# Residual graph convolution, five gated graph steps and a Tanh output layer

A Trainium2 kernel in raw Bass, and a series of changes to it. Each change is traced through the code, then its result is given.

The kernel runs five engine programs in one block, with explicit semaphores between them. After a first graph layer whose state is kept in `ST`, the middle loops run the gate groups and node updates: products in PSUM banks on the tensor engine, combined by the scalar and vector engines. At the end, `out1(b)` writes two products per block into banks 0 to 3, the scalar engine applies Tanh into `TT`, and `out2(b)` writes four 128-row products into the halves of two gate banks, incrementing `o2_ready` once per filled bank. The vector engine adds each gate bank to `x1o`, writes two tiles of `res` and increments `o2_dve`, and the sync engine stores four tiles after every second increment. `out2` also waits for `o2_dve` before it refills a gate bank.

## The inputs

The reference program's inputs, by name, type and shape:

~~~text
x: float32 [2048, 256]
adj: int32 [2048, 2048]
L0_gnn_W_self: float32 [256, 256]
L0_gnn_b_self: float32 [256]
L0_gnn_W_nb: float32 [256, 256]
L0_gnn_b_nb: float32 [256]
L0_gnn_W_comb: float32 [512, 256]
L0_gnn_b_comb: float32 [256]
L1_gnn_in_W: float32 [256, 256]
L1_gnn_in_b: float32 [256]
L1_gnn_out_W: float32 [256, 256]
L1_gnn_out_b: float32 [256]
L1_gnn_r_W: float32 [256, 768]
L1_gnn_r_b: float32 [256]
L1_gnn_z_W: float32 [256, 768]
L1_gnn_z_b: float32 [256]
L1_gnn_h_W: float32 [256, 768]
L1_gnn_h_b: float32 [256]
L1_gnn_o1_W: float32 [256, 256]
L1_gnn_o1_b: float32 [256]
L1_gnn_o2_W: float32 [256, 256]
L1_gnn_o2_b: float32 [256]
~~~

## The kernel

This version passes the check below. Parts that the changes do not touch are left out, as marked.

~~~python
import concourse.bass as bass
from concourse import mybir
from contextlib import ExitStack
FP32 = mybir.dt.float32
FP16 = mybir.dt.float16
BF16 = mybir.dt.bfloat16
INT32 = mybir.dt.int32
ALU = mybir.AluOpType
ACT = mybir.ActivationFunctionType
P = 128
N = 2048
D = 256
NT = N // P
FT = D // P
NB = 4
BN = N // NB
BT = BN // P
GATES = 3 * D
KG = 6
STEPS = 5
HALF = NT // 2
M1, M2, M3, M4, M5, M6, M7 = range(7)
PLAIN = (M1, M6, M5, M2, M7, M3, M4)
EARLY = (M1, M2, M6, M5, M7, M3, M4)
LATE = (M1, M5, M2, M6, M3, M7, M4)
GATE = (M1, M5, M6, M2, M7, M3, M4)
FIRST = -2
LOADS = (M1, M6, M5, M2, M7, M3, M4)
SLOTS = 6
PARTS, AT_U2, AT_U3 = 9, 3, 9
ORDER = (0, 2, 1, 3)
LEAVES = ("L11", "L22", "L12", "L21")
SCALE = 2.0 ** 11
EPS = 1e-5
RING = 3
LEAD = 3
C_ID, C_ONE, C_END = 0, P, 2 * P
STAGE_AT = [8, 13, 14]
H2_BANKS = [6, 6, 6, 4]
H2_AT = 12
HIGH_AT = [1, 4, 8]
LOW_AT = [2, 5, 9]
TURN_AT = [4, 7, 10, 12]
WARM = 10
def graph_net(nc, x, adj, w_in, w_out, wg_t, w0_t, w_comb, w_o, cols, b_comb, o2_b, consts, out):
    ctx = ExitStack()
    with ctx:
        def sb(name, shape, dt):
            return ctx.enter_context(nc.sbuf_tensor(name, shape, dt))
        def sem(name):
            return ctx.enter_context(nc.semaphore(name))
        fused_d = nc.dram_tensor("fused_d", [P, 4, GATES], FP32, kind="Internal").ap()
        x1_d = nc.dram_tensor("x1_d", [P, NT, D], FP32, kind="Internal").ap()
        quad_d = nc.dram_tensor("quad_d", [2, 2, 7, P, HALF, BN], FP16, kind="Internal").ap()
        KB = 1024
# ... lines 56 to 58 left out
        def at(name, offset, shape, dt):
            return nc.alloc_sbuf_tensor_at(name, shape, dt, offset=slab_at + offset)
        A = at("A", 0, [P, NB, NT, BN], FP16)
        AT = at("AT", 64 * KB, [P, NB, NT, BN], FP16)
        SN = at("SN", 128 * KB, [P, NT, 2, D], FP16)
        work = at("work", 144 * KB, [P, 16384], mybir.dt.uint8)
        WG = at("WG", 160 * KB, [P, KG, GATES], FP32)
        ST = at("ST", 178 * KB, [P, FT, N], FP32)
        H = at("H", 194 * KB, [P, FT, BN], FP32)
        DR = at("DR", 198 * KB, [P, N], FP16)
# ... lines 69 to 72 left out
        LF = at("LF", 32 * KB, [P, 7, HALF, 2, P], FP16)
# ... lines 74 to 83 left out
        XS = at("XS", 152 * KB, [P, 4, BN], FP32)
# ... lines 85 to 91 left out
        first_XS = at("first_XS", 120 * KB, [P, 4, BN], FP32)
        x1o = at("x1o", 96 * KB, [P, NT, D], FP32)
        res = at("res", 112 * KB, [P, NT, D], FP32)
        TT = at("TT", 0, [P, 2, 2, BN], FP32)
        wo = at("wo", 8 * KB, [P, 2, 2 * D], FP32)
# ... lines 97 to 99 left out
        col = sb("col", [P, 16], FP32)
        gcol = sb("gcol", [P, 2, 6], FP32)
        degA = sb("degA", [P, NT, 4], FP32)
        degT = sb("degT", [P, NT, NB], FP32)
# ... lines 104 to 136 left out
        bank = [ctx.enter_context(nc.psum_tensor(f"bank{i}", [P, 512], FP32)) for i in range(8)]
        gate_bank = bank[4:8]
        ld_c, ld_w0, ld_o = sem("ld_c"), sem("ld_w0"), sem("ld_o")
        ld_w = [sem(f"ld_w_{w}") for w in ("in", "out")]
        ld_x = [sem(f"ld_x{i}") for i in range(2)]
        ld_ring = [sem(f"ld_ring{i}") for i in range(RING)]
        st_fused, st_x1, st_out = sem("st_fused"), sem("st_x1"), sem("st_out")
        id16_ready = sem("id16_ready")
        left_ready = sem("left_ready")
# ... lines 146 to 166 left out
        deg_ready, deg_out = sem("deg_ready"), sem("deg_out")
        agg_done = sem("agg_done")
        pq_act, pq_dve = sem("pq_act"), sem("pq_dve")
        quads_out, sums_out = sem("quads_out"), [sem(f"sums_out{i}") for i in range(5)]
        quad_sum = sem("quad_sum")
        ld_slot = [sem(f"ld_slot{i}") for i in range(SLOTS)]
        ld_w7, w7_ready = sem("ld_w7"), sem("w7_ready")
        prod_ready = sem("prod_ready")
        prod_act, prod_dve = sem("prod_act"), sem("prod_dve")
        x_ready = sem("x_ready")
        part_ready, part_act, part_dve = sem("part_ready"), sem("part_act"), sem("part_dve")
        value_ready, squashed = sem("value_ready"), sem("squashed")
        rs2_ready, kept_ready = sem("rs2_ready"), sem("kept_ready")
        own_ready, reset_ready = sem("own_ready"), sem("reset_ready")
        late_sum = sem("late_sum")
        moved, node_ready = sem("moved"), sem("node_ready")
        leaf_ready, leaf_act, leaf_sum = sem("leaf_ready"), sem("leaf_act"), sem("leaf_sum")
        leaf_hi, leaf_lo = sem("leaf_hi"), sem("leaf_lo")
        o1_ready, o1_act, o2_ready, o2_dve = sem("o1_ready"), sem("o1_act"), sem("o2_ready"), sem("o2_dve")
        dve_chain = sem("dve_chain")
        block = ctx.enter_context(nc.Block())
        def quad(m, c, half):
            return m[:, c, :, :].rearrange("p (u h q) n -> p u h (q n)", u=2, h=2)[:, :, half, :]
        def half_banks(g):
            return bank[4 * (g % 2):4 * (g % 2) + 4]
        def x_of(n):
            return (X11, X12, X21, X22) if n >= 0 else first_X[n - FIRST]
        def xt_of(n):
            return (XT2, XT3, XT4) if n >= 0 else first_XT[n - FIRST]
        def xs_of(n):
            return XS if n >= 0 else first_XS
        def rt_of(n):
            return (RT2 if n >= 0 else first_RT2), RT3, RT4
        def bufs_of(n):
            return gate_buf if n >= 0 else first_gate
        def gate_place(n, j, op):
            return (LATE if n == FIRST + 1 and j == 0 else GATE).index(op)
        def place(n, x, op):
            return (EARLY if n % 2 == 0 and x == 0 else PLAIN).index(op)
        def act_place(n, x, what):
            return (("m1", "c11", "m5") if n % 2 == 0 and x == 0 else ("m1", "m5", "c11")).index(what)
        def leaf_tiles(p):
            return [(f, BT * (2 * p + h) + q) for f in range(2) for h in range(2) for q in range(BT)]
        @block.sync
        def _(sp):
# ... lines 212 to 256 left out
                sp.wait_ge(sums_out[2 + e], 16 * 2)
            sp.wait_ge(sums_out[4], 16 * 4)
            sp.wait_ge(agg_done, NB)
            for k in range(14 * 2 * (STEPS - 1)):
                n, y, i = k // 14, k // 7 % 2, k % 7
                if k == 3:
                    sp.wait_ge(part_ready, 7 * 5)
                if k == 4:
                    sp.wait_ge(node_ready, 8)
                if k >= SLOTS:
                    o = k - SLOTS
                    sp.wait_ge(prod_ready, 7 * (o // 7) + place(o // 14, o // 7 % 2, LOADS[o % 7]) + 1)
                sp.dma_start(slot[k % SLOTS][:, :, :], quad_d[y, n % 2, LOADS[i]]).then_inc(ld_slot[k % SLOTS], 16)
            sp.wait_ge(prod_ready, 7 * 4 * (STEPS - 1))
            sp.dma_start(wo[:, :, :], w_o.rearrange("(k p) n -> p k n", p=P)).then_inc(ld_o, 16)
            sp.dma_start(x1o[:, :, :], x1_d).then_inc(ld_o, 16)
            sp.dma_start(ob[:, :], o2_b.partition_broadcast(P)).then_inc(ld_o, 16)
            out_v = out.rearrange("(t p) d -> p t d", p=P)
            for b in range(NB):
                sp.wait_ge(o2_dve, 2 * (b + 1))
                sp.dma_start(out_v[:, BT * b:BT * b + BT, :], res[:, BT * b:BT * b + BT, :]).then_inc(st_out, 16)
            sp.wait_ge(st_out, 16 * NB)
        @block.gpsimd
        def _(pool):
            pool.wait_ge(ld_c, 48)
            for w in range(2):
                pool.wait_ge(ld_w[w], 32)
                for j in range(2):
                    nc.gpsimd.tensor_scalar(scaled[:, w, j, :], wgR[w][:, j, :], col[:, 2 * w + j:2 * w + j + 1], None,
                                            ALU.mult).then_inc(gsum, 1)
                pool.wait_ge(gsum, 3 * w + 2)
                nc.gpsimd.tensor_tensor(scaled[:, w, 0, :], scaled[:, w, 0, :], scaled[:, w, 1, :],
                                        ALU.add).then_inc(gsum, 1)
            pool.wait_ge(fused_out, 8)
            pool.dma_start(fused_d, fusedS).then_inc(st_fused, 16)
            for b in range(NB):
                pool.wait_ge(x1_ready, BT * (b + 1))
                pool.dma_start(x1_d[:, BT * b:BT * b + BT, :], xs[:, BT * b:BT * b + BT, :]).then_inc(st_x1, 16)
        @block.tensor
        def _(pe):
            ident = cst[:, C_ID:C_ID + P]
            def mm(o, l, r, start, stop, again=False):
                return pe.matmul(o, l, r, start=start, stop=stop, skip_group_check=again)
            pe.wait_ge(warm, 2)
            for e in range(WARM):
                mm(bank[7][:, :], idle16[:, 0:P], idle16[:, :], True, True)
            for e in range(4):
                w, f = e // 2, e % 2
# ... lines 305 to 308 left out
                for part, (lo, hi) in enumerate(((0, 512), (512, GATES))):
                    for j in range(2):
                        last = mm(bank[4 + 2 * (e % 2) + part][:, 0:hi - lo], ioR[:, w, j, f * P:f * P + P],
                                  wgR[w][:, j, lo:hi], j == 0, j == 1)
                    last.then_inc(fused_ready, 1)
            def turn_h(b):
                pe.wait_ge(h_ready, b + 1)
# ... lines 316 to 320 left out
                for f in range(FT):
                    for q in range(BT):
                        last = pe.transpose(bank[6 + f][:, q * P:q * P + P],
                                            h32[:, BT * b + q, f * P:f * P + P], ident)
                last.then_inc(hT_ready, 1)
            pe.wait_ge(ld_c, 48)
            pe.wait_ge(ld_w0, 32)
            for w in range(2):
                for i in range(2):
                    for j in range(2):
                        last = mm(bank[w][:, i * D:i * D + D], w0R[:, j, w * D + i * P:w * D + i * P + P],
                                  wcR[:, 2 * w + j, :], j == 0, j == 1)
            last.then_inc(w12_sum, 1)
            def biases():
                pe.wait_ge(left_ready, 1)
                pe.wait_ge(fused_out, 8)
                for j in range(4):
                    mm(bank[7][:, 0:D], L0[:, j, :], wcR[:, j, :], j == 0, False)
                mm(bank[7][:, 0:D], cst[0:1, C_ONE:C_ONE + P], b_combR[0:1, :], False, True)
                pe.wait_ge(gsum, 6)
                for w in range(2):
                    for t in range(6):
                        last = mm(bank[6][:, 6 * w + t:6 * w + t + 1], scaled[:, w, 0, t * P:t * P + P],
                                  cst[:, C_ONE:C_ONE + 1], True, True)
                last.then_inc(setup_done, 1)
            def turn_adj(i):
                b, m = i // NT, i % NT
# ... lines 348 to 357 left out
                for q in range(BT):
                    last = pe.transpose(o[:, q * P:q * P + P], A[:, m // BT, BT * b + q, m % BT * P:m % BT * P + P], id16[:, :])
                last.then_inc(tr_ready, 1)
            def mean_sum(i):
                b, m = i // NT, i % NT
# ... lines 363 to 373 left out
                for s in range(2):
                    for f in range(FT):
                        mm(bank[f][:, :], hi_lo[:, m, s, f * P:f * P + P], mk, m == 0 and s == 0,
                           m == NT - 1 and s == 1)
                for q in range(BT):
                    last = pe.matmul(bank[2][:, BT * b + q:BT * b + q + 1], mk[:, q * P:q * P + P],
                                     one16[:, 0:1], start=(i == 0 and q == 0), stop=(m == NT - 1),
                                     skip_group_check=True)
                last.then_inc(mask_used, 1)
            def dense(b, half):
                if b == 0:
# ... lines 385 to 397 left out
                for q in (2 * half, 2 * half + 1):
                    o = bank[6 + q % 2]
                    for f in range(FT):
                        last = mm(o[:, D:2 * D], H[:, f, q * P:q * P + P], W12[:, 2 + f, :], f == 0, f == 1)
                    last.then_inc(dense_ready, 1)
            def turn_h2(b):
                pe.wait_ge(h2_ready, b + 1)
                pair = H2_BANKS[b]
                for f in range(FT):
                    for q in range(BT):
                        last = pe.transpose(bank[pair + f][:, q * P:q * P + P], h2[:, q, f * P:f * P + P], ident)
                last.then_inc(h2T_ready, 1)
            for i in range(LEAD):
                turn_adj(i)
# ... lines 412 to 440 left out
            def spread_degrees(w):
                for t in range(NT):
                    last = mm(gate_bank[t // BT][:, (t % BT) * P:(t % BT) * P + P], one16[:, :],
                              diag[:, w, t, :], True, True)
                    if t % BT == BT - 1:
                        last.then_inc(deg_ready, 1)
            def leaf(p, op, o):
                f, h = {"L11": (0, 0), "L12": (0, 1), "L22": (1, 1), "L21": (1, 0)}[op]
                for q in range(BT):
                    n0 = (2 * p + h) * BN + q * P
                    last = pe.transpose(o[:, q * P:q * P + P], ST[:, f, n0:n0 + P], ident)
                last.then_inc(leaf_ready, 1)
            def product(n, x, op, o, k0, k1):
                k = 14 * n + 7 * x + LOADS.index(op)
# ... lines 455 to 462 left out
                if k1 == HALF:
                    last.then_inc(prod_ready, 1)
            def products(n, x):
                s, p = n // 2, n % 2
# ... lines 467 to 512 left out
            def gate_group(n, j, last_step):
# ... lines 514 to 529 left out
                def part(op, o, alone=False):
                    for k in range(FT):
                        mm(o[:, :], W7[:, op, j, k, :], right[op][:, k, :],
                           k == 0 and (alone or op in (M1, M5, M6)), False, True)
                    mm(o[:, :], W7[:, op, j, 2, :], third[op], False, True, True).then_inc(part_ready, 1)
                def turn_fresh():
                    if j == 0 and p == 1 and not last_step:
                        other = half_banks(g - 1)
                        pe.wait_ge(node_ready, 4 * u)
                        for e in range(4):
                            leaf(0, LEAVES[e], other[e])
# ... lines 541 to 645 left out
            def out1(b):
                if b == 0:
                    pe.wait_ge(node_ready, 8 * STEPS - 4)
                    pe.wait_ge(value_ready, 24 * STEPS - 4)
                if b == 2:
                    pe.wait_ge(node_ready, 8 * STEPS)
                if b >= 2:
                    pe.wait_ge(o1_act, 2 * (b - 1))
                for o in range(2):
                    for f in range(FT):
                        last = mm(bank[2 * (b % 2) + o][:, :], wo[:, f, o * P:o * P + P],
                                  ST[:, f, b * BN:b * BN + BN], f == 0, f == 1)
                    last.then_inc(o1_ready, 1)
            def out2(b):
                pe.wait_ge(o1_act, 2 * (b + 1))
                if b == 0:
                    pe.wait_ge(value_ready, 24 * STEPS)
                if b >= 2:
                    pe.wait_ge(o2_dve, 2 * (b - 1))
                for q in range(BT):
                    for o in range(2):
                        last = mm(gate_bank[2 * (b % 2) + q // 2][:, (q % 2) * D:(q % 2) * D + D],
                                  TT[:, b % 2, o, q * P:q * P + P], wo[:, o, D:2 * D], o == 0, o == 1)
                    if q % 2 == 1:
                        last.then_inc(o2_ready, 1)
            out1(0)
            for b in range(NB):
                if b + 1 < NB:
                    out1(b + 1)
                out2(b)
        @block.scalar
        def _(act):
            def copy(o, i, scale=1.0, **kw):
                return nc.scalar.activation(o, i, ACT.Copy, scale=scale, **kw)
            act.dma_start(cst[:, :], consts).then_inc(ld_c, 16)
            act.dma_start(col[:, :], cols).then_inc(ld_c, 16)
            act.dma_start(b_combR[0:1, :], b_comb).then_inc(ld_c, 16)
            def convert(k, r):
                b, c, h = k // 8, k // 2 % 4, k % 2
                if r == 0:
                    act.wait_ge(ld_ring[k % RING], 16 * (k // RING + 1))
                if k == 16:
# ... lines 688 to 692 left out
            def move_adj(i):
                b, m = i // NT, i % NT
                act.wait_ge(tr_ready, i + 1)
                if i == NT:
                    act.wait_ge(hT_ready, NB)
                    act.wait_ge(h_lo, 4)
                if i == 3 * NT:
                    act.wait_ge(st_fused, 16)
                copy(AT[:, b, m, :], bank[3 + (i + 1) % 3][:, 0:256].bitcast(FP16),
                     accum_out=degT[:, m, b:b + 1]).then_inc(at_act, 1)
# ... lines 703 to 714 left out
            def high(q):
                act.wait_ge(h_ready, q + 1)
                nc.scalar.activation(hi_lo[:, BT * q:BT * q + BT, 0, :], h32[:, BT * q:BT * q + BT, :],
                                     ACT.Relu).then_inc(h_hi, 1)
            def move_h(q):
                act.wait_ge(hT_ready, q + 1)
                nc.scalar.activation(ST[:, 0, q * BN:q * BN + BN], bank[6][:, :], ACT.Relu,
                                     scale=1.0 / SCALE).then_inc(hT_act, 1)
            def combined():
                act.wait_ge(setup_done, 1)
                copy(gcol[:, :, :].rearrange("p w t -> p (w t)"), bank[6][:, 0:12])
                copy(bias0, bank[7][:, 0:D]).then_inc(gcol_out, 1)
            high(0)
# ... lines 728 to 732 left out
                def sums():
                    act.wait_ge(mask_used, NT * (b + 1))
                    if b > 0:
                        act.wait_ge(h2T_ready, b)
                        act.wait_ge(sn_lo, b)
                    copy(H[:, 0, :], bank[0][:, :], 1.0 / SCALE).then_inc(agg_act, 1)
                def root():
                    act.wait_ge(var_ready, b + 2)
                    nc.scalar.activation(nrm[:, 1, 0:BT], nrm[:, 0, 0:BT], ACT.Sqrt).then_inc(sqrt_ready, 1)
                def state():
                    act.wait_ge(h2_ready, b + 1)
                    act.wait_ge(st_x1, 16 * (b + 1))
                    copy(SN[:, BT * b:BT * b + BT, 0, :], h2, SCALE).then_inc(sn_hi, 1)
                def turned():
                    act.wait_ge(h2T_ready, b + 1)
                    copy(ST[:, 0, b * BN:b * BN + BN], bank[H2_BANKS[b]][:, :]).then_inc(s_act, 1)
                return sums, root, state, turned
            for i in range(NT * NB):
                k = 2 * (i // 4 + 1) + i % 4 // 2
                if i == 0:
                    move_adj(0)
                if k < 8 * NB:
                    convert(k, i % 2)
                if i % NT == 0 and i:
                    block_end(i // NT - 1)[0]()
                if i % 2 == 0 and i:
                    move_adj(i)
                if i in HIGH_AT:
                    high(HIGH_AT.index(i) + 1)
                if i == LEAD:
                    combined()
                if i - LEAD in TURN_AT:
                    move_h(TURN_AT.index(i - LEAD))
                if i >= NT and i % NT in STAGE_AT:
                    block_end(i // NT - 1)[1 + STAGE_AT.index(i % NT)]()
            sums, root, state, turned = block_end(NB - 1)
            for stage in (sums, root, state, turned):
                stage()
            def out_pq(b):
                act.wait_ge(agg_done, b + 1)
                for f in range(FT):
                    copy(first_X[b // 2][b % 2][:, f, :], half_banks(b)[f][:, :]).then_inc(pq_act, 1)
            def leaf_first(i, order, banks):
                p, k0 = i % 2, BT * (i % 2)
                for op in order:
                    at_op = LEAVES.index(op)
                    act.wait_ge(leaf_ready, 4 * i + at_op + 1)
                    act.wait_ge(leaf_lo, 7 * i)
                    o = banks[op][:, :].rearrange("p (q n) -> p q n", q=BT)
                    copy(fresh[op][:, :, :], o).then_inc(leaf_act, 1)
                    copy(LF[:, (M1, M4, M2)[at_op], k0:k0 + BT, 0, :], o, SCALE).then_inc(leaf_hi, 1)
            def leaf_sums(i):
                k0 = BT * (i % 2)
                for count, op, m in ((2, "S2", M6), (1, "S1", M5), (3, "S3", M7), (4, "S4", M3)):
                    act.wait_ge(leaf_sum, 4 * i + count)
                    copy(LF[:, m, k0:k0 + BT, 0, :], fresh[op][:, :, :], SCALE).then_inc(leaf_hi, 1)
# ... lines 789 to 795 left out
                def take(what):
                    op, o, i = {"m1": (M1, m1, a), "m5": (M5, m5, c), "c11": (M2, x1f[:, 0, :], a)}[what]
                    act.wait_ge(prod_ready, base + place(n, x, op) + 1)
                    if what == "m5" and x == 1:
                        act.wait_ge(node_ready, 4 * (n - FIRST))
                    copy(o, i[:, :]).then_inc(prod_act, 1)
# ... lines 802 to 839 left out
                    if fresh_here and i == 1:
                        leaf_sums(n + 1)
                    if i == 2 and j == 2 and p == 1 and not last_step:
                        leaf_first(n + 2, ("L11",), {"L11": a})
            for b in range(NB):
                out_pq(b)
            for n in range(FIRST, 2 * (STEPS - 1)):
                for x in range(2 if n >= 0 else 0):
                    products(n, x)
                for j in range(3):
                    gate_group(n, j, n // 2 == STEPS - 2)
            for b in range(NB):
                for o in range(2):
                    act.wait_ge(o1_ready, 2 * b + o + 1)
                    if b >= 2:
                        act.wait_ge(o2_ready, 2 * (b - 1))
                    nc.scalar.activation(TT[:, b % 2, o, :], bank[2 * (b % 2) + o][:, :], ACT.Tanh,
                                         bias=col[:, 8 + o:9 + o]).then_inc(o1_act, 1)
        @block.vector
        def _(dve):
            v = nc.vector
            chain = [0]
            def link(ins):
                chain[0] += 1
                ins.then_inc(dve_chain, 1)
                dve.wait_ge(dve_chain, chain[0])
            def row_stats(tiles, base):
                for t in tiles:
                    if base == 0 and len(tiles) == NT and t % 8 == 0:
                        dve.wait_ge(ld_x[t // 8], 16)
                    ins = v.bn_stats(stat[:, t - base, :], xs[:, t, :])
                link(ins)
            def variance(tiles, base):
                for t in tiles:
                    ins = v.bn_aggr(mv[:, t - base, :], stat[:, t - base, :])
                link(ins)
                n = len(tiles)
                v.tensor_scalar(nrm[:, 0, 0:n], mv[:, 0:n, 1], EPS, None, ALU.add).then_inc(var_ready, 1)
            v.memset(idle16, 0.0).then_inc(warm, 1)
            v.memset(nrm[:, 3, 0:1], 1.0).then_inc(warm, 1)
# ... lines 880 to 887 left out
            def newton(n, count):
# ... lines 889 to 891 left out
                link(v.tensor_tensor(sc, sc, ve, ALU.mult))
                link(v.tensor_tensor(sc, sc, rt, ALU.add))
                link(v.tensor_scalar(sc, sc, 0.5, None, ALU.mult))
                link(v.reciprocal(rs, sc))
# ... lines 896 to 898 left out
            def normal(q):
                for t in range(BT * q, BT * q + BT):
                    ins = v.tensor_scalar(h32[:, t, :], xs[:, t, :], mv[:, t, 0:1], nrm[:, 3, t:t + 1],
                                          ALU.subtract, ALU.mult)
                ins.then_inc(h_ready, 1)
            def low(q):
                dve.wait_ge(h_ready, q + 1)
                dve.wait_ge(h_hi, q + 1)
                v.scalar_tensor_tensor(out=hi_lo[:, BT * q:BT * q + BT, 1, :], in0=h32[:, BT * q:BT * q + BT, :],
                                       scalar=0.0, in1=hi_lo[:, BT * q:BT * q + BT, 0, :],
                                       op0=ALU.max, op1=ALU.subtract).then_inc(h_lo, 1)
            def turned_h(q):
                dve.wait_ge(hT_ready, q + 1)
                v.tensor_scalar(ST[:, 1, q * BN:q * BN + BN], bank[7][:, :], 0.0, 1.0 / SCALE,
                                ALU.max, ALU.mult).then_inc(hT_dve, 1)
# ... lines 914 to 916 left out
            def move_adj(i):
                b, m = i // NT, i % NT
                dve.wait_ge(tr_ready, i + 1)
                if i == 3 * NT + 1:
                    dve.wait_ge(st_fused, 16)
                v.tensor_scalar(AT[:, b, m, :], bank[3 + (i + 1) % 3][:, 0:256].bitcast(FP16), 1.0, None, ALU.mult,
                                ALU.add, accum_out=degT[:, m, b:b + 1]).then_inc(at_dve, 1)
            def make_mask(i):
                b, m = i // NT, i % NT
                if i % 2 == 0:
                    dve.wait_ge(at_act, i // 2 + 1)
                else:
                    dve.wait_ge(at_dve, i // 2 + 1)
                if i >= 4:
                    dve.wait_ge(mask_used, i - 3)
                v.tensor_scalar(mask[:, i % 4, :], AT[:, b, m, :], 0.0, None, ALU.is_gt).then_inc(mask_ready, 1)
            def sums(b):
                dve.wait_ge(mask_used, NT * (b + 1))
                if b > 0:
                    dve.wait_ge(h2T_ready, b)
                    dve.wait_ge(sn_hi, b)
                v.tensor_scalar(H[:, 1, :], bank[1][:, :], 1.0 / SCALE, None, ALU.mult).then_inc(agg_dve, 1)
                tiles = slice(BT * b, BT * b + BT)
                v.tensor_scalar(rdeg[:, tiles], bank[2][:, tiles], 1.0, None, ALU.max).then_inc(rdeg_ready, 1)
                dve.wait_ge(rdeg_ready, b + 1)
                link(v.reciprocal(rdeg[:, tiles], rdeg[:, tiles]))
            def residual(b, half):
                for q in (2 * half, 2 * half + 1):
                    t = BT * b + q
                    o = bank[6 + q % 2]
                    u = u_tmp[:, :]
                    dve.wait_ge(dense_ready, t + 1)
                    link(v.scalar_tensor_tensor(out=u, in0=o[:, D:2 * D], scalar=rdeg[:, t:t + 1], in1=bias0,
                                                op0=ALU.mult, op1=ALU.add))
                    link(v.tensor_tensor(u, u, o[:, 0:D], ALU.add))
                    v.scalar_tensor_tensor(out=xs[:, t, :], in0=u, scalar=0.0, in1=xs[:, t, :],
                                           op0=ALU.max, op1=ALU.add).then_inc(x1_ready, 1)
                    dve.wait_ge(x1_ready, t + 1)
            def normed(b, q0, q1):
                dve.wait_ge(dense_ready, BT * (b + 1))
                for q in range(q0, q1):
                    ins = v.tensor_scalar(h2[:, q, :], xs[:, BT * b + q, :], mv[:, q, 0:1], nrm[:, 3, q:q + 1],
                                          ALU.subtract, ALU.mult)
                if q1 == BT:
                    link(ins)
                    v.tensor_scalar(Hf, Hf, 0.0, None, ALU.max).then_inc(h2_ready, 1)
            def state(b):
                dve.wait_ge(sn_hi, b + 1)
                tiles = slice(BT * b, BT * b + BT)
                v.scalar_tensor_tensor(out=SN[:, tiles, 1, :], in0=h2, scalar=SCALE, in1=SN[:, tiles, 0, :],
                                       op0=ALU.mult, op1=ALU.subtract).then_inc(sn_lo, 1)
            def turned(b):
                dve.wait_ge(h2T_ready, b + 1)
                v.tensor_copy(ST[:, 1, b * BN:b * BN + BN], bank[H2_BANKS[b] + 1][:, :]).then_inc(s_dve, 1)
            for i in range(NT * NB + 1):
                if i:
                    make_mask(i - 1)
                if i - LEAD in TURN_AT:
                    turned_h(TURN_AT.index(i - LEAD))
                if i % NT == 0 and i:
                    sums(i // NT - 1)
# ... lines 978 to 1003 left out
            dve.wait_ge(at_act, NT * NB // 2)
            v.tensor_reduce(degs[:, 0, :], degA[:, :, :], mybir.AxisListType.X, ALU.add)
            v.tensor_reduce(degs[:, 1, :], degT[:, :, :], mybir.AxisListType.X, ALU.add)
            row_stats(range(BT * (NB - 1), NT), BT * (NB - 1))
            variance(range(BT * (NB - 1), NT), BT * (NB - 1))
# ... lines 1009 to 1014 left out
            def out_degrees(w, dst):
                for b in range(NB):
                    dve.wait_ge(deg_ready, NB * w + b + 1)
                    v.tensor_copy(dst[:, b * BN:b * BN + BN], gate_bank[b][:, :]).then_inc(deg_out, 1)
            out_degrees(0, degA_all)
            state(NB - 1)
# ... lines 1021 to 1024 left out
            def out_pq(b):
                dve.wait_ge(agg_done, b + 1)
                for f in range(FT):
                    v.tensor_copy(first_X[b // 2][2 + b % 2][:, f, :], half_banks(b)[2 + f][:, :]).then_inc(pq_dve, 1)
            def leaf_sums(i, l21):
# ... lines 1030 to 1032 left out
                dve.wait_ge(leaf_lo, 7 * i + 3)
                v.tensor_tensor(l22, l21, l22, ALU.add).then_inc(leaf_sum, 1)
                dve.wait_ge(leaf_sum, 4 * i + 1)
                v.tensor_tensor(s2, l22, l11, ALU.subtract).then_inc(leaf_sum, 1)
# ... lines 1037 to 1039 left out
            SPLITS = (("L11", M1), ("L22", M4), ("L12", M2), ("S2", M6), ("S1", M5), ("S3", M7), ("S4", M3))
# ... lines 1041 to 1063 left out
            def first_change(n):
                x11, x12, x21, x22 = x_of(n)
                v.tensor_tensor(x12[:, :, :], x12[:, :, :], x11[:, :, :], ALU.subtract).then_inc(x_ready, 1)
# ... lines 1067 to 1075 left out
            def products(n, x):
# ... lines 1077 to 1082 left out
                def taken(what):
                    dve.wait_ge(prod_act, 3 * done + act_place(n, x, what) + 1)
                dve.wait_ge(prod_ready, base + place(n, x, M6) + 1)
                taken("m1")
                v.tensor_tensor(u2, b[:, :], m1, ALU.add).then_inc(prod_dve, 1)
                dve.wait_ge(prod_ready, base + place(n, x, M7) + 1)
                v.tensor_tensor(u3, b[:, :], m1, ALU.add).then_inc(prod_dve, 1)
                dve.wait_ge(prod_ready, base + place(n, x, M3) + 1)
                dve.wait_ge(prod_dve, 5 * done + 1)
                v.tensor_tensor(x2[:, 0, :], c[:, :], u2, ALU.add).then_inc(prod_dve, 1)
                dve.wait_ge(prod_dve, 5 * done + 2)
                taken("m5")
                v.tensor_tensor(x2[:, 1, :], u3, m5, ALU.add).then_inc(prod_dve, 1)
                if x == 1:
                    dve.wait_ge(prod_dve, 5 * done + 4)
                    dve.wait_ge(x_ready, 4 * u + 1)
                    v.tensor_tensor(XT2[:, :, :], X22[:, :, :], X12[:, :, :], ALU.subtract).then_inc(x_ready, 1)
                dve.wait_ge(prod_ready, base + place(n, x, M4) + 1)
                v.tensor_tensor(x1[:, 1, :], b[:, :], m1, ALU.add).then_inc(prod_dve, 1)
                taken("c11")
                dve.wait_ge(prod_dve, 5 * done + 5)
# ... lines 1104 to 1109 left out
            def squash_wait(n, j, i):
                dve.wait_ge(squashed, 12 * (n - FIRST) + 4 * j + i + 1)
            def state_of(n, tile):
                f, h = ((0, 0), (0, 1), (1, 1), (1, 0))[tile]
                c0 = (2 * (n % 2) + h) * BN
                return ST[:, f, c0:c0 + BN]
            def four_sums(ready, base, t1, t2, t3, t4, b11, b12, b21, b22):
                v.tensor_tensor(t1, b12, b11, ALU.subtract).then_inc(ready, 1)
                dve.wait_ge(ready, base + 1)
                v.tensor_tensor(t2, b22, t1, ALU.subtract).then_inc(ready, 1)
                dve.wait_ge(ready, base + 2)
                v.tensor_tensor(t3, t2, b11, ALU.subtract).then_inc(ready, 1)
                v.tensor_tensor(t4, b21, t2, ALU.subtract).then_inc(ready, 1)
            def own_sums(n):
                xs_, u = xs_of(n), n - FIRST
                if u >= 2:
                    dve.wait_ge(node_ready, 4 * (u - 1))
                four_sums(own_ready, 4 * u, xs_[:, 0, :], xs_[:, 1, :], xs_[:, 2, :], xs_[:, 3, :],
                          state_of(n, 0), state_of(n, 1), state_of(n, 3), state_of(n, 2))
            def reset_sums(n):
                b, u = bufs_of(n)[0], n - FIRST
                rt2, rt3, rt4 = rt_of(n)
                dve.wait_ge(rs2_ready, 4 * u + 4)
                four_sums(reset_ready, 4 * u, b[:, 1, :], rt2[:, :], rt3[:, :], rt4[:, :],
                          b[:, 0, :], b[:, 1, :], b[:, 3, :], b[:, 2, :])
            def reset_times_state(n, first, end):
                for i in range(first, end):
                    squash_wait(n, 0, i)
                    o = bufs_of(n)[0][:, ORDER[i], :]
                    v.tensor_tensor(o, o, state_of(n, ORDER[i]), ALU.mult).then_inc(rs2_ready, 1)
# ... lines 1140 to 1148 left out
            def renew(n, i):
                u = n - FIRST
                squash_wait(n, 2, i)
                o, s = bufs_of(n)[2][:, ORDER[i], :], state_of(n, ORDER[i])
                v.tensor_tensor(o, o, bufs_of(n)[1][:, ORDER[i], :], ALU.mult).then_inc(moved, 1)
                dve.wait_ge(moved, 4 * u + i + 1)
                dve.wait_ge(kept_ready, 4 * u + i + 1)
                v.tensor_tensor(s, o, s, ALU.subtract).then_inc(node_ready, 1)
            def gate_group(n, j, last_step):
# ... lines 1158 to 1168 left out
                def step(ins):
                    parts[0] += 1
                    ins.then_inc(part_dve, 1)
                def own_wait():
                    dve.wait_ge(part_dve, parts[0])
                def add_bias(o, i, f, nodes):
                    t = 2 * j + f
                    step(v.scalar_tensor_tensor(out=o, in0=degA_all[:, nodes], scalar=gcol[:, 0, t:t + 1],
                                                in1=i, op0=ALU.mult, op1=ALU.add))
                    own_wait()
                    return v.scalar_tensor_tensor(out=o, in0=degT_all[:, nodes], scalar=gcol[:, 1, t:t + 1],
                                                  in1=o, op0=ALU.mult, op1=ALU.add)
                def ready(op):
                    dve.wait_ge(part_ready, 7 * done + gate_place(n, j, op) + 1)
                def products_of(op):
                    return {M2: a, M3: c, M4: d if late else b, M6: b, M7: b}[op][:, :]
# ... lines 1185 to 1194 left out
                own_wait()
                step(v.tensor_tensor(buf[:, 1, :], products_of(M6), buf[:, 1, :], ALU.add))
                if not late:
                    assert parts[0] == PARTS * done + AT_U2
# ... lines 1199 to 1208 left out
                own_wait()
                step(v.tensor_tensor(u3, products_of(M7), m1, ALU.add))
                assert parts[0] == PARTS * done + AT_U3 == PARTS * (done + 1)
                own_wait()
                v.tensor_tensor(buf[:, 2, :], u3, buf[:, 2, :], ALU.add).then_inc(value_ready, 1)
                if late:
                    v.tensor_tensor(buf[:, 3, :], products_of(M7), buf[:, 3, :], ALU.add).then_inc(late_sum, 1)
                if j == 1:
                    reset_sums(n)
# ... lines 1218 to 1221 left out
                ready(M3)
                v.tensor_tensor(buf[:, 1, :], products_of(M3), buf[:, 1, :], ALU.add).then_inc(value_ready, 1)
                if fresh_here:
                    leaf_low(n + 1, 3, 7)
# ... lines 1226 to 1234 left out
                if late:
                    dve.wait_ge(late_sum, 1)
                v.tensor_tensor(buf[:, 3, :], products_of(M4), buf[:, 3, :], ALU.add).then_inc(value_ready, 1)
                if j == 2:
                    renew(n, 2)
# ... lines 1240 to 1255 left out
            w = [W7[:, m, :, :, :].rearrange("p j k c -> p (j k c)") for m in range(7)]
            for i, (o, i0, i1, op) in enumerate(((M5, M7, M4, ALU.add), (M7, M1, M7, ALU.subtract),
                                                 (M6, M5, M1, ALU.subtract), (M3, M2, M6, ALU.subtract))):
                v.tensor_tensor(w[o], w[i0], w[i1], op).then_inc(w7_ready, 1)
# ... lines 1260 to 1277 left out
                        leaf_sums(i, half_banks(5 * n - 1)[1])
                        leaf_low(i, 3, 7)
                    products(n, 0)
                    own_sums(n)
                    products(n, 1)
                for j in range(3):
                    if j == 1:
                        reset_times_state(n, 2, 4)
                        if n == FIRST:
                            dve.wait_ge(sums_out[4], 16 * 4)
                    if j == 2:
                        keep(n)
                    gate_group(n, j, n // 2 == STEPS - 2)
            dve.wait_ge(ld_o, 48)
            for t in range(NT):
                ins = v.tensor_tensor(x1o[:, t, :], x1o[:, t, :], ob[:, :], ALU.add)
            ins.then_inc(dve_chain, 1)
            dve.wait_ge(dve_chain, last_chain + 1)
            for e in range(2 * NB):
                dve.wait_ge(o2_ready, e + 1)
                tiles = slice(2 * e, 2 * e + 2)
                v.tensor_tensor(res[:, tiles, :].rearrange("p t d -> p (t d)"),
                                gate_bank[e % 4][:, :],
                                x1o[:, tiles, :].rearrange("p t d -> p (t d)"), ALU.add).then_inc(o2_dve, 1)
def kernel(**inputs):
    import numpy as np
    import concourse.bacc as bacc
    from concourse.bass_utils import run_bass_kernel_spmd
    a = {k: np.asarray(v) for k, v in inputs.items()}
    f = np.float32
    consts = np.zeros((P, C_END), f)
    consts[:, C_ID:C_ID + P] = np.eye(P, dtype=f)
    consts[:, C_ONE:C_ONE + P] = 1.0
    two = lambda v: v.reshape(2, P).T
    arrays = {
        "x": a["x"], "adj": a["adj"],
        "w_in": a["L1_gnn_in_W"], "w_out": a["L1_gnn_out_W"],
        "wg_t": np.concatenate([a["L1_gnn_r_W"].T, a["L1_gnn_z_W"].T, a["L1_gnn_h_W"].T], 1),
        "w0_t": np.concatenate([a["L0_gnn_W_self"].T, a["L0_gnn_W_nb"].T], 1),
        "w_comb": a["L0_gnn_W_comb"],
        "w_o": np.concatenate([a["L1_gnn_o1_W"].T, a["L1_gnn_o2_W"].T], 1),
        "cols": np.concatenate([two(a["L1_gnn_in_b"]), two(a["L1_gnn_out_b"]), two(a["L0_gnn_b_self"]),
                                two(a["L0_gnn_b_nb"]), two(a["L1_gnn_o1_b"])]
                               + [two(a[f"L1_gnn_{g}_b"]) for g in "rzh"], 1),
        "b_comb": a["L0_gnn_b_comb"][None],
        "o2_b": a["L1_gnn_o2_b"],
        "consts": consts,
    }
    arrays = {k: np.ascontiguousarray(v) for k, v in arrays.items()}
    nc = bacc.Bacc("TRN2", target_bir_lowering=False, num_devices=1)
    args = [nc.dram_tensor(f"in_{k}", v.shape, mybir.dt.from_np(v.dtype), kind="ExternalInput").ap()
            for k, v in arrays.items()]
    out = nc.dram_tensor("out", (N, D), FP32, kind="ExternalOutput").ap()
    graph_net(nc, *args, out)
    r = run_bass_kernel_spmd(nc, [{f"in_{k}": v for k, v in arrays.items()}], core_ids=[0])
    return r.results[0]["out"]
~~~

## The check

Each version is built for the chip and then run in the instruction-level simulator with its race detector on. The run must end, and the outputs must be finite and agree with the reference within bounds. A version can fail by a data race (a PSUM bank conflict among them), a semaphore race, a deadlock, NaN or inf, wrong values, a read of memory that it has not written, or a refusal by the build. The simulator fills memory that was never written with NaN and refuses most reads of bytes that still belong to an earlier tile.

## Change 1, to the kernel above

~~~diff
--- before.py
+++ after.py
@@ -1293,7 +1293,7 @@
                 ins = v.tensor_tensor(x1o[:, t, :], x1o[:, t, :], ob[:, :], ALU.add)
             ins.then_inc(dve_chain, 1)
             dve.wait_ge(dve_chain, last_chain + 1)
-            for e in range(2 * NB):
+            for e in range(2 * NB - 1):
                 dve.wait_ge(o2_ready, e + 1)
                 tiles = slice(2 * e, 2 * e + 2)
                 v.tensor_tensor(res[:, tiles, :].rearrange("p t d -> p (t d)"),
~~~

The change ends the last vector loop, which adds gate_bank results to x1o and writes res, one iteration earlier, at 2 * NB - 1. Two things are to be checked: whether o2_dve still reaches every count that the sync and tensor engines wait for, and whether every tile of res that is stored to out has been written.

Each trip of `for e in range(2 * NB - 1):` ends in `.then_inc(o2_dve, 1)`. With NB = 4 there are 7 trips, e = 0 to 6, so `o2_dve` stops at 7. The tensor engine asks in `pe.wait_ge(o2_dve, 2 * (b - 1))` for 2 at b = 2 and 4 at b = 3. Both are met, so out2(3) runs and `o2_ready` reaches 8. The sync engine asks in `sp.wait_ge(o2_dve, 2 * (b + 1))` for 2, 4, 6 and then 8. Its fourth wait needs one increment more than the loop gives.

The trip that is gone is e = 7, whose `tiles = slice(2 * e, 2 * e + 2)` means tiles 14 and 15 of `res`. The fourth store reads tiles 12 to 15, two of them without their sums. That fault is never met, because the store stands behind the wait for 8.

The vector program ends after its seventh trip, and the tensor and scalar programs also run to their ends. None of them has an increment of `o2_dve` left to make. Sync stays parked at 7 against 8, and the run cannot end.

Verdict: it deadlocks.

Result: the version deadlocked.

~~~text
DeadlockException: Deadlock detected!
simulate(): machine quiescent with 5 timeline(s) still parked — deadlock:
  The program has branches, so an instruction said to be still to come may never run.
  Core 0: SP is stuck at I-484 (DMACopy, kernel.py:277): o2_dve (Sem193) is 7 and must be >= 8. Everything found on this core that adds to it has run; DVE I-8826 (TensorTensor, kernel.py:1299) is the last in program order.
  Core 0: DVE is stuck at I-8837 (EventSemaphore, just after kernel.py:1299): barrier_Pool_Activation_PE_DVE_SP_release (Sem97) is 0 and must be >= 1. PL I-8842 (EventSemaphore) would add 4, but comes 1 instruction after I-8841, where PL is stuck.
[cut]
~~~

## Change 2, to the kernel above

~~~diff
--- before.py
+++ after.py
@@ -182,6 +182,7 @@
         moved, node_ready = sem("moved"), sem("node_ready")
         leaf_ready, leaf_act, leaf_sum = sem("leaf_ready"), sem("leaf_act"), sem("leaf_sum")
         leaf_hi, leaf_lo = sem("leaf_hi"), sem("leaf_lo")
+        st_last = sem("st_last")
         o1_ready, o1_act, o2_ready, o2_dve = sem("o1_ready"), sem("o1_act"), sem("o2_ready"), sem("o2_dve")
         dve_chain = sem("dve_chain")
         block = ctx.enter_context(nc.Block())
@@ -272,10 +273,15 @@
             sp.dma_start(x1o[:, :, :], x1_d).then_inc(ld_o, 16)
             sp.dma_start(ob[:, :], o2_b.partition_broadcast(P)).then_inc(ld_o, 16)
             out_v = out.rearrange("(t p) d -> p t d", p=P)
-            for b in range(NB):
+            for b in range(NB - 1):
                 sp.wait_ge(o2_dve, 2 * (b + 1))
                 sp.dma_start(out_v[:, BT * b:BT * b + BT, :], res[:, BT * b:BT * b + BT, :]).then_inc(st_out, 16)
-            sp.wait_ge(st_out, 16 * NB)
+            sp.wait_ge(o2_dve, 2 * NB - 1)
+            sp.dma_start(out_v[:, NT - 4:NT - 2, :], res[:, NT - 4:NT - 2, :]).then_inc(st_out, 16)
+            sp.wait_ge(o2_dve, 2 * NB + 1)
+            sp.dma_start(out_v[:, NT - 1, :], res[:, NT - 1, :]).then_inc(st_out, 16)
+            sp.wait_ge(st_out, 16 * (NB + 1))
+            sp.wait_ge(st_last, 16)
         @block.gpsimd
         def _(pool):
             pool.wait_ge(ld_c, 48)
@@ -666,7 +672,7 @@
                     for o in range(2):
                         last = mm(gate_bank[2 * (b % 2) + q // 2][:, (q % 2) * D:(q % 2) * D + D],
                                   TT[:, b % 2, o, q * P:q * P + P], wo[:, o, D:2 * D], o == 0, o == 1)
-                    if q % 2 == 1:
+                    if q % 2 == 1 or (b == NB - 1 and q == 2):
                         last.then_inc(o2_ready, 1)
             out1(0)
             for b in range(NB):
@@ -855,6 +861,8 @@
                         act.wait_ge(o2_ready, 2 * (b - 1))
                     nc.scalar.activation(TT[:, b % 2, o, :], bank[2 * (b % 2) + o][:, :], ACT.Tanh,
                                          bias=col[:, 8 + o:9 + o]).then_inc(o1_act, 1)
+            act.wait_ge(o2_dve, 2 * NB)
+            act.dma_start(out.rearrange("(t p) d -> p t d", p=P)[:, NT - 2, :], res[:, NT - 2, :]).then_inc(st_last, 16)
         @block.vector
         def _(dve):
             v = nc.vector
@@ -1293,12 +1301,17 @@
                 ins = v.tensor_tensor(x1o[:, t, :], x1o[:, t, :], ob[:, :], ALU.add)
             ins.then_inc(dve_chain, 1)
             dve.wait_ge(dve_chain, last_chain + 1)
-            for e in range(2 * NB):
+            for e in range(2 * NB - 1):
                 dve.wait_ge(o2_ready, e + 1)
                 tiles = slice(2 * e, 2 * e + 2)
                 v.tensor_tensor(res[:, tiles, :].rearrange("p t d -> p (t d)"),
                                 gate_bank[e % 4][:, :],
                                 x1o[:, tiles, :].rearrange("p t d -> p (t d)"), ALU.add).then_inc(o2_dve, 1)
+            for e in range(2):
+                dve.wait_ge(o2_ready, 2 * NB + e)
+                t = NT - 2 + e
+                v.tensor_tensor(res[:, t, :], gate_bank[3][:, e * D:e * D + D], x1o[:, t, :],
+                                ALU.add).then_inc(o2_dve, 1)
 def kernel(**inputs):
     import numpy as np
     import concourse.bacc as bacc
~~~

The change handles the last two output tiles one at a time, with an extra o2_ready increment, separate additions from gate_bank[3], and separate stores from sync and scalar. Two things are to be checked: whether each o2_dve count that releases a store implies its res tiles are written, and whether the tensor engine's q == 3 writes to gate_bank[3] stay apart from the vector read of its first half.

The loop's 7 trips write tiles 0 to 13 and bring `o2_dve` to 7; the two additions write tiles 14 and 15 and bring it to 8 and 9. Sync waits for 7 before tiles 12 and 13 and for 9 before tile 15, and scalar waits for 8 before tile 14. The vector queue is strict FIFO, so each count stands for its tiles. `st_out` gets five stores, 80, and `st_last` gets 16.

In out2(3), `gate_bank[2 * (b % 2) + q // 2]` is gate_bank[3] for q = 2, columns 0 to 255, and for q = 3, columns 256 to 511. The increments at q = 1, 2 and 3 are counts 7, 8 and 9. The first addition waits for 8, so it is ordered after q = 2 but not after q = 3, and the two matmuls of q = 3 follow with no wait in front of them.

Vector thus reads one half of the bank while tensor may be writing the other, on the same 128 partitions. The Trainium skill's PSUM page states that two engines on one bank and quadrant collide even at disjoint columns, with no arbitration by the hardware, so a chip is harmed too.

Verdict: it fails with a data race.

Result: the version failed with a data race.

~~~text
PsumBankConflict: PSUM bank conflict (core 0): DVE READ(bank7) and the earlier PE WRITE(bank7) both use PSUM bank 7, partitions 0-31, and nothing orders them: the earlier instruction is PE instruction #4089 and engine DVE is only synchronized with PE instructions through #4087. Two engines may not access one 2048-byte PSUM bank within the same 32-partition quadrant at the same time, reads included and whether or not their bytes overlap (here partitions 0-127 on PE and 0-127 on DVE): the bank is one single-ported RAM per partition and the hardware does not arbitrate. On trn2 the NEFF runs to completion and NRT reports TRAINIUM_NC_ERROR_TYPE_PSUM_COLLISION (NRT_EXEC_COMPLETED_WITH_ERR, code 1004), a colliding read can return corrupted data and a colliding Activation or DVE write is mostly dropped; measured for every pairing of a PE write, an Activation read or write and a DVE read or write in one block, clean across quadrants and across banks. Order the two with a semaphore wait, or put them on different banks. (neuron-cc's scheduler fences such pairs, in a pass concourse does not run; Tile serializes the accesses to each PSUM bank.)
[cut]
~~~

## Change 3, to the kernel above

~~~diff
--- before.py
+++ after.py
@@ -182,6 +182,7 @@
         moved, node_ready = sem("moved"), sem("node_ready")
         leaf_ready, leaf_act, leaf_sum = sem("leaf_ready"), sem("leaf_act"), sem("leaf_sum")
         leaf_hi, leaf_lo = sem("leaf_hi"), sem("leaf_lo")
+        st_last = sem("st_last")
         o1_ready, o1_act, o2_ready, o2_dve = sem("o1_ready"), sem("o1_act"), sem("o2_ready"), sem("o2_dve")
         dve_chain = sem("dve_chain")
         block = ctx.enter_context(nc.Block())
@@ -1293,12 +1294,17 @@
                 ins = v.tensor_tensor(x1o[:, t, :], x1o[:, t, :], ob[:, :], ALU.add)
             ins.then_inc(dve_chain, 1)
             dve.wait_ge(dve_chain, last_chain + 1)
-            for e in range(2 * NB):
+            for e in range(2 * NB - 1):
                 dve.wait_ge(o2_ready, e + 1)
                 tiles = slice(2 * e, 2 * e + 2)
                 v.tensor_tensor(res[:, tiles, :].rearrange("p t d -> p (t d)"),
                                 gate_bank[e % 4][:, :],
                                 x1o[:, tiles, :].rearrange("p t d -> p (t d)"), ALU.add).then_inc(o2_dve, 1)
+            for e in range(2):
+                dve.wait_ge(o2_ready, 2 * NB + e)
+                t = NT - 2 + e
+                v.tensor_tensor(res[:, t, :], (gate_bank[3], bank[0])[e][:, 0:D], x1o[:, t, :],
+                                ALU.add).then_inc(o2_dve, 1)
 def kernel(**inputs):
     import numpy as np
     import concourse.bacc as bacc
~~~

The change declares st_last and replaces the last vector iteration with two single-tile additions, reading gate_bank[3] and bank[0]. Two things are to be checked: whether bank[0][:, 0:D] holds the out2 result for tile NT - 1 when it is read, and whether the tensor engine increments o2_ready up to the 2 * NB + 1 that the second addition waits for.

`out1(b)` writes `bank[2 * (b % 2) + o]`, so bank[0] last receives block 2's input to the Tanh. `out2` writes gate_bank only, banks 4 to 7, and puts tile 15's product in the second half of gate_bank[3]. `out2` increments `o2_ready` where `q % 2 == 1`, 8 times in all. The second addition waits for 9, so the vector engine parks there and never reads bank[0].

What decides is the unchanged store on sync. The loop's 7 trips write tiles 0 to 13 and give `o2_dve` 7. The first addition passes its wait for 8, writes tile 14 alone and gives 8. At b = 3, `sp.wait_ge(o2_dve, 2 * (b + 1))` asks for 8, and the store reads tiles 12 to 15.

Tile 15 has not been written. `res` starts at 112 KB with 1 KB per tile, so tile 15 lies at 127 KB, in a range that earlier buffers such as `AT`, 64 KB to 128 KB, were also given. The simulator refuses such a read. The parked vector engine does not hold the store back, so the refusal comes before any deadlock.

Verdict: it reads memory that it has not written, or goes out of bounds.

Result: the version read memory that it had not written, or went out of bounds.

~~~text
RuntimeError: Attempt to read data for sbuf tensor res_106 (id: 64) accessed memory that's potentially conflicting with
  - slot3_60 (line 60, 
~~~

## Change 4, to the kernel above

~~~diff
--- before.py
+++ after.py
@@ -182,6 +182,7 @@
         moved, node_ready = sem("moved"), sem("node_ready")
         leaf_ready, leaf_act, leaf_sum = sem("leaf_ready"), sem("leaf_act"), sem("leaf_sum")
         leaf_hi, leaf_lo = sem("leaf_hi"), sem("leaf_lo")
+        st_last = sem("st_last")
         o1_ready, o1_act, o2_ready, o2_dve = sem("o1_ready"), sem("o1_act"), sem("o2_ready"), sem("o2_dve")
         dve_chain = sem("dve_chain")
         block = ctx.enter_context(nc.Block())
@@ -272,10 +273,15 @@
             sp.dma_start(x1o[:, :, :], x1_d).then_inc(ld_o, 16)
             sp.dma_start(ob[:, :], o2_b.partition_broadcast(P)).then_inc(ld_o, 16)
             out_v = out.rearrange("(t p) d -> p t d", p=P)
-            for b in range(NB):
+            for b in range(NB - 1):
                 sp.wait_ge(o2_dve, 2 * (b + 1))
                 sp.dma_start(out_v[:, BT * b:BT * b + BT, :], res[:, BT * b:BT * b + BT, :]).then_inc(st_out, 16)
-            sp.wait_ge(st_out, 16 * NB)
+            sp.wait_ge(o2_dve, 2 * NB - 1)
+            sp.dma_start(out_v[:, NT - 4:NT - 2, :], res[:, NT - 4:NT - 2, :]).then_inc(st_out, 16)
+            sp.wait_ge(o2_dve, 2 * NB + 1)
+            sp.dma_start(out_v[:, NT - 1, :], res[:, NT - 1, :]).then_inc(st_out, 16)
+            sp.wait_ge(st_out, 16 * (NB + 1))
+            sp.wait_ge(st_last, 16)
         @block.gpsimd
         def _(pool):
             pool.wait_ge(ld_c, 48)
@@ -663,10 +669,13 @@
                 if b >= 2:
                     pe.wait_ge(o2_dve, 2 * (b - 1))
                 for q in range(BT):
+                    to = gate_bank[2 * (b % 2) + q // 2][:, (q % 2) * D:(q % 2) * D + D]
+                    if b == NB - 1 and q == BT - 1:
+                        to = bank[0][:, 0:D]
                     for o in range(2):
-                        last = mm(gate_bank[2 * (b % 2) + q // 2][:, (q % 2) * D:(q % 2) * D + D],
+                        last = mm(to,
                                   TT[:, b % 2, o, q * P:q * P + P], wo[:, o, D:2 * D], o == 0, o == 1)
-                    if q % 2 == 1:
+                    if q % 2 == 1 or (b == NB - 1 and q == 2):
                         last.then_inc(o2_ready, 1)
             out1(0)
             for b in range(NB):
@@ -855,6 +864,8 @@
                         act.wait_ge(o2_ready, 2 * (b - 1))
                     nc.scalar.activation(TT[:, b % 2, o, :], bank[2 * (b % 2) + o][:, :], ACT.Tanh,
                                          bias=col[:, 8 + o:9 + o]).then_inc(o1_act, 1)
+            act.wait_ge(o2_dve, 2 * NB)
+            act.dma_start(out.rearrange("(t p) d -> p t d", p=P)[:, NT - 2, :], res[:, NT - 2, :]).then_inc(st_last, 16)
         @block.vector
         def _(dve):
             v = nc.vector
@@ -1293,12 +1304,17 @@
                 ins = v.tensor_tensor(x1o[:, t, :], x1o[:, t, :], ob[:, :], ALU.add)
             ins.then_inc(dve_chain, 1)
             dve.wait_ge(dve_chain, last_chain + 1)
-            for e in range(2 * NB):
+            for e in range(2 * NB - 1):
                 dve.wait_ge(o2_ready, e + 1)
                 tiles = slice(2 * e, 2 * e + 2)
                 v.tensor_tensor(res[:, tiles, :].rearrange("p t d -> p (t d)"),
                                 gate_bank[e % 4][:, :],
                                 x1o[:, tiles, :].rearrange("p t d -> p (t d)"), ALU.add).then_inc(o2_dve, 1)
+            for e in range(2):
+                dve.wait_ge(o2_ready, 2 * NB + e)
+                t = NT - 2 + e
+                v.tensor_tensor(res[:, t, :], (gate_bank[3], bank[0])[e][:, 0:D], x1o[:, t, :],
+                                ALU.add).then_inc(o2_dve, 1)
 def kernel(**inputs):
     import numpy as np
     import concourse.bacc as bacc
~~~

The change handles the last two output tiles one at a time, with the final product in bank[0] and separate additions and stores. Two things are to be checked: whether the scalar engine's Tanh reads of bank[0] are finished before out2 writes there, and whether the o2_ready and o2_dve counts release each addition and store only after its own data is written.

Tanh reads bank[0] for b = 0 and b = 2 with o = 0, and each of its 8 activations increments `o1_act`. out2(3) starts with `pe.wait_ge(o1_act, 2 * (b + 1))`, which is 8, so every Tanh read is finished before q = 3 writes bank[0]. The writes of out1(2) there come earlier in the tensor engine's order, and the start flag at o = 0 overwrites what they left.

`o2_ready` reaches 6 after out2(2), then 7, 8 and 9 at q = 1, 2 and 3 of the last block. Trip e = 6 waits for 7 and reads gate_bank[2]. The first addition waits for 8 and reads gate_bank[3], which no later matmul writes, since q = 3 goes to bank[0]. The second waits for 9 and reads bank[0].

The additions give `o2_dve` 8 for tile 14 and 9 for tile 15, after 7 for tiles 12 and 13. Sync waits for 7 and 9 and scalar for 8 before storing exactly these tiles. The vector queue is FIFO and each tile is written once. `st_out` ends at 80 and `st_last` at 16, as awaited.

Verdict: it passes the check.

Result: the version passed the check.

## Change 5, on top of change 4

~~~diff
--- before.py
+++ after.py
@@ -1304,7 +1304,7 @@
                 ins = v.tensor_tensor(x1o[:, t, :], x1o[:, t, :], ob[:, :], ALU.add)
             ins.then_inc(dve_chain, 1)
             dve.wait_ge(dve_chain, last_chain + 1)
-            for e in range(2 * NB - 1):
+            for e in range(2 * NB):
                 dve.wait_ge(o2_ready, e + 1)
                 tiles = slice(2 * e, 2 * e + 2)
                 v.tensor_tensor(res[:, tiles, :].rearrange("p t d -> p (t d)"),
~~~

The change lengthens the vector loop over whole gate banks by one iteration, to 2 * NB, ahead of the two single-tile additions. Two things are to be checked: whether each o2_dve count that releases a store of res still stands for the final value of its tile, and whether no tile of res is written while a store may be reading it.

In the version it starts from, `o2_dve` 7, 8 and 9 stand for tiles 12 and 13, tile 14, and tile 15. Now trip e = 7 waits for `o2_ready` 8, reads all of gate_bank[3], writes tiles 14 and 15 and makes count 8. The two additions make 9 and 10. Sync's wait for `2 * NB + 1` is met by tile 14's addition, before the product in bank[0] reaches tile 15, which meanwhile holds a sum from the half bank that out2(3) did not write.

At count 8, scalar's store may read tile 14 while its addition rewrites it. Yet that store needs trip 7 finished, and the rewrite does not. The addition for t = 14 waits for `o2_ready` 8, the count that had released trip 7. The latest vector work that this count reaches back to is what passes out2(3)'s `pe.wait_ge(o2_dve, 2 * (b - 1))`, which is 4, trip e = 3.

No wait on `o2_dve` stands between trip 7 and the addition, so two writes of tile 14 in `res` are unordered; this is met first. They carry equal sums, but the shifted counts harm a chip as well.

Verdict: it fails with a data race.

Result: the version failed with a data race.

~~~text
RaceCondition: Single-core race (core 0)
WRITE(res_106) without proper synchronization with prior op WRITE(res_106) which is DVE instruction #1244, but this WRITE is only synchronized with DVE instructions through #1240.
Prior Instruction I-8833 : DVE TensorTensor wait:S[o2_ready]>=8 out=[dt.float32@res_106_set+3584:[[4096, 128], [1, 512]]] in=[dt.float32@bank7_set:[[512, 128], [1, 512]], dt.float32@x1o_105_set+3584:[[4096, 128], [1, 512]]] op=AluOpType.add  update:S[o2_dve]++1
Current Instruction I-8835 : DVE TensorTensor wait:S[o2_ready]>=8 out=[dt.float32@res_106_set+3584:[[4096, 128], [1, 256]]] in=[dt.float32@bank7_set:[[512, 128], [1, 256]], dt.float32@x1o_105_set+3584:[[4096, 128], [1, 256]]] op=AluOpType.add  update:S[o2_dve]++1
~~~
